# A change to a kernel

A Trainium2 kernel in raw Bass. Each change is traced through the code before it is run; then its result is given, and at the end why.

## The inputs

From the reference program:

~~~python
kernel_name = 'mk_flamingo_gated_d2_seqx_r8_30edf2'
~~~

The reference program's inputs, by name, type and shape:

~~~text
x: float32 [8, 256, 256]
ctx_1024: float32 [8, 64, 128]
g_xattn: float32 [2]
g_ffn: float32 [2]
L0_xattn_Wq: float32 [256, 2048]
L0_xattn_Wk: float32 [128, 2048]
L0_xattn_Wv: float32 [128, 2048]
L0_xattn_Wo: float32 [2048, 256]
L0_xattn_gq: float32 [128]
L0_xattn_gk: float32 [128]
L0_ffn_router_weight: float32 [64, 256]
L0_ffn_e_bias: float32 [64]
L0_ffn_w_gate: float32 [64, 256, 88]
L0_ffn_w_up: float32 [64, 256, 88]
L0_ffn_w_down: float32 [64, 88, 256]
L0_ffn_sh_gate: float32 [256, 88]
L0_ffn_sh_up: float32 [256, 88]
L0_ffn_sh_down: float32 [88, 256]
L1_xattn_Wq: float32 [256, 256]
L1_xattn_bq: float32 [256]
L1_xattn_Wk: float32 [128, 256]
L1_xattn_bk: float32 [256]
L1_xattn_Wv: float32 [128, 256]
L1_xattn_bv: float32 [256]
L1_xattn_Wkv_dca: float32 [128, 512]
L1_xattn_bkv_dca: float32 [512]
L1_xattn_qn_w: float32 [16]
L1_xattn_qn_b: float32 [16]
L1_xattn_kn_w: float32 [16]
L1_xattn_kn_b: float32 [16]
L1_xattn_kn_dca_w: float32 [16]
L1_xattn_kn_dca_b: float32 [16]
L1_xattn_Wo: float32 [256, 256]
L1_xattn_bo: float32 [256]
L1_ffn_gate_weight: float32 [8, 256]
L1_ffn_gate_up_weights: float32 [8, 352, 256]
L1_ffn_down_weights: float32 [8, 256, 176]
L1_ffn_shared_gate_up: float32 [704, 256]
L1_ffn_shared_down: float32 [256, 352]
~~~

## The kernel

This version passes the check below. Parts that the changes do not touch are left out, as marked.

~~~python
from contextlib import ExitStack
import concourse.bass as bass
from concourse import mybir
F32 = mybir.dt.float32
I32 = mybir.dt.int32
ACT = mybir.ActivationFunctionType
ALU = mybir.AluOpType
AX = mybir.AxisListType
P = 128
B, SQ, DIM = 8, 256, 256
SKV, CDIM = 64, 128
T = B * SQ
NT = T // P
G = 4
NG = NT // G
C = DIM // P
H0, D0 = 16, 128
E0, I0, K0 = 64, 88, 8
# ... lines 19 to 24 stand in the diff
FAR = 1e30
EPS0 = 1e-5
EPS1 = 1e-6
class Ring:
    def __init__(self, banks, full, free):
        self.banks, self.full, self.free = banks, full, free
    def end(self):
        return RingEnd(self)
class RingEnd:
    def __init__(self, ring):
        self.ring, self.base, self.even, self.k = ring, 0, 0, 0
    def at(self, before, each=0, i=0):
        assert each % 2 == 0
        self.base, self.even, self.k = before + each * i, before % 2, 0
# ... lines 39 to 42 left out
    def fill(self, pe):
        pos, bank = self._take()
        if not (isinstance(pos, int) and pos < len(self.ring.banks)):
            pe.wait_ge(self.ring.free, pos - len(self.ring.banks) + 1)
        return bank
    def read(self, eng):
        pos, bank = self._take()
        eng.wait_ge(self.ring.full, pos + 1)
        return bank
    def evacuated(self, eng, back=1):
        eng.wait_ge(self.ring.free, self.base + self.k - back + 1)
# ... lines 54 to 57 left out
        self.eng, self.sem, self.base, self.k = eng, sem, 0, 0
    def at(self, base):
        self.base, self.k = base, 0
    def add(self, ins):
        ins.then_inc(self.sem, 1)
        self.k += 1
        return self.k
    def wait(self, k=None):
        self.eng.wait_ge(self.sem, self.base + (self.k if k is None else k))
def flamingo(nc, a, out, stages=4):
    with ExitStack() as ctx:
        def sb(name, shape, dt=F32, scope=ctx):
            return scope.enter_context(nc.sbuf_tensor(name, shape, dt))
        def sem(name):
            return ctx.enter_context(nc.semaphore(name))
        bank = [ctx.enter_context(nc.psum_tensor(f"bank{n}", [P, 512], F32)) for n in range(8)]
        q_ring = Ring([bank[0], bank[1]], sem("q_full"), sem("q_free"))
        s_ring = Ring([bank[2], bank[3]], sem("s_full"), sem("s_free"))
        t_ring = Ring([bank[4], bank[5]], sem("t_full"), sem("t_free"))
        o_banks = [bank[6], bank[7]]
        n_bank = bank[7]
        x = sb("x", [P, NT, DIM])
# ... lines 80 to 85 stand in the diff
        stats = sb("stats", [P, G, 6])
        mv = sb("mv", [P, G, 2])
        var = sb("var", [P, G])
        rstd = sb("rstd", [P, G])
        soft = sb("soft", [P, G, 1024])
        attnT = sb("attnT", [P, 2, 8, P])
        small = sb("small", [P, G, 2, 32])
# ... lines 93 to 97 left out
        before = sb("before", [P, 8, 8])
# ... lines 99 to 103 left out
        spare = sb("spare", [P, E0])
# ... lines 105 to 107 left out
        ctx_rows = sb("ctx_rows", [P, CDIM])
        ctxT = sb("ctxT", [P, 3 * SKV])
# ... lines 110 to 127 left out
        y2_rows = sb("y2_rows", [P, 2, K0 * DIM])
        y2_sum = sb("y2_sum", [P, 2, DIM])
# ... lines 130 to 146 left out
        combine_w = sb("combine_w", [P, G, E1 + 2])
        act_v = soft[:].rearrange("p j n -> p (j n)")[:, 0:2 * FC * P].rearrange("p (b n) -> p b n", b=2)
# ... lines 149 to 176 stand in the diff
        y2 = nc.dram_tensor("y2", (K0 * T + E0 * CAP, DIM), F32, kind="Internal").ap()
        const_ready = sem("const_ready")
# ... lines 179 to 186 left out
        ctx_loaded = sem("ctx_loaded")
        dve_chain = sem("dve_chain")
        wait_done, pe_wait_done, pool_wait_done = sem("wait_done"), sem("pe_wait_done"), sem("pool_wait_done")
        ln_var = sem("ln_var")
        ln_rstd = sem("ln_rstd")
        xn_ready = sem("xn_ready")
# ... lines 193 to 199 left out
        shifted = sem("shifted")
        exp_done = sem("exp_done")
        attn_ready = sem("attn_ready")
        o_full = sem("o_full")
# ... lines 204 to 214 left out
        slot_chain = sem("slot_chain")
# ... lines 216 to 223 left out
        y2_loaded = [sem(f"y2_loaded{q}") for q in range(2)]
        y2_used = sem("y2_used")
# ... lines 226 to 239 stand in the diff
        gate_shifted = sem("gate_shifted")
        gate_exp = sem("gate_exp")
# ... lines 242 to 244 left out
        ctx_d = a["ctx_1024"].rearrange("b s c -> (b s) c")
# ... lines 246 to 248 left out
        Q2, S2, T2 = Q_PREP + Q_STEP * NG - 8, S_PREP + S_STEP * NG - 8, T_PREP + T_STEP * NG - 6
        QR, SR, TR = 2, 2, 4
# ... lines 251 to 257 stand in the diff
        @block.sync
        def _(sp):
            sp.dma_start(x[:, 0:G, :], x_d[:, 0:G, :]).then_inc(x_loaded, 16)
            sp.dma_start(ctx_rows[:], ctx_d[0:P, :]).then_inc(ctx_loaded, 16)
            sp.dma_start(wk[:], a["L0_xattn_Wk"]).then_inc(w1_loaded, 16)
# ... lines 263 to 283 left out
            for e in done1.values():
                sp.wait_ge(e, 1)
            for q in range(4):
# ... lines 287 to 303 stand in the diff
                    sp.dma_start(kn[b0 + MAIN:b0 + SKV, n, :], a["L1_xattn_kn_dca_" + name].partition_broadcast(
                        SKV - MAIN)).then_inc(w3_loaded, 16)
            sp.dma_start(ctx_rows[:], ctx_d[0:P, :]).then_inc(ctx_loaded, 16)
# ... lines 307 to 310 left out
            for q in range(4):
                sp.wait_ge(y_stored[q], 32 * NQ)
            y2_d = y2[0:K0 * T, :].rearrange("(n p k) d -> n p (k d)", p=P, k=K0)
            def load_y2(n, q):
                sp.dma_start(y2_rows[:, q], y2_d[bass.ds(n, 1)].rearrange("n p k -> p (n k)")).then_inc(
# ... lines 316 to 335 stand in the diff
            sp.wait_ge(stored, 16)
        @block.gpsimd
        def _(pool):
            pool.memset(ident[:], 0.0).then_inc(ident_zero, 1)
# ... lines 340 to 348 left out
            pool.affine_select(out=before[:], in_=before[:], compare_op=ALU.is_gt, fill=0.0,
                               base=0, pattern=[[1, 8], [-1, 8]], channel_multiplier=0).then_inc(r_const, 1)
            pool.affine_select(out=ident[:], in_=ident[:], compare_op=ALU.not_equal, fill=1.0,
                               base=0, pattern=[[-1, P]], channel_multiplier=1).then_inc(const_ready, 1)
            def inverse_root(dst, src, n, wanted, done, value):
                pool.wait_ge(wanted, value)
                pool.tensor_tensor(dst, src, neghalf[:, 0:n], ALU.pow).then_inc(done, 1)
# ... lines 356 to 390 left out
                    scatter(i, q)
# ... lines 392 to 402 stand in the diff
                            k_blocks[:, b, c], k1T[:, c, b * SKV:(b + 1) * SKV].unsqueeze(1).to_broadcast([P, 8, SKV]),
                            head_mask[:].unsqueeze(2).to_broadcast([P, 8, SKV]), ALU.mult).then_inc(k_blocks_ready, 1)
            for q in range(4):
                pool.wait_ge(y_stored[q], 32 * NQ)
            pool.memset(head_mask[:], 1.0).then_inc(mask_step, 1)
            pool.wait_ge(mask_step, 1)
            pool.affine_select(out=head_mask[:], in_=head_mask[:], compare_op=ALU.is_ge, fill=0.0, base=0,
                               pattern=[[-D1, 8]], channel_multiplier=1).then_inc(mask_step, 1)
            pool.wait_ge(mask_step, 2)
# ... lines 412 to 421 stand in the diff
            ch = Chain(dve, dve_chain)
            dve.memset(ones[:], 1.0).then_inc(const_ready, 1)
            dve.sem_inc(o_read, 2)
# ... lines 425 to 427 left out
            def layer_norm(m, eps, i=None, dst=xn):
                i = m if i is None else i
                dve.sem_inc(wait_done, 1)
                for j in range(G):
                    ch.add(dve.bn_stats(stats[:, j, :], x[:, G * i + j, :]))
                ch.wait()
                dve.sem_inc(wait_done, 1)
                for j in range(G):
                    ch.add(dve.bn_aggr(mv[:, j, :], stats[:, j, :]))
                ch.wait()
                dve.tensor_scalar(var[:], mv[:, :, 1], eps, None, ALU.add).then_inc(ln_var, 1)
                dve.wait_ge(ln_rstd, m + 1)
                for j in range(G):
                    dve.tensor_scalar(dst[:, j, 0:DIM], x[:, G * i + j, :], mv[:, j, 0:1], rstd[:, j:j + 1],
                                      ALU.subtract, ALU.mult).then_inc(xn_ready, 1)
# ... lines 443 to 487 left out
            LN_CHAIN, K_CHAIN, SOFT_CHAIN = 2 * G, 2, 4 * G
            PREP_CHAIN = LN_CHAIN + K_CHAIN
            STEP_CHAIN = LN_CHAIN + K_CHAIN + SOFT_CHAIN
# ... lines 491 to 661 left out
            def experts(i, last):
                qr.at(Q3, 4, i)
                for q in range(4):
# ... lines 665 to 674 left out
                    for e in range(2):
                        dve.tensor_scalar(y[:, q, e, :], o_banks[q % 2][:, e * DIM:(e + 1) * DIM],
                                          xg[:, q, e, bass.ds(DIM + 8 * i + 2 * q + e, 1)], None,
                                          ALU.mult).then_inc(y_ready if e else idx_ready, 1)
            first_step = 0
            experts(0, False)
# ... lines 681 to 755 stand in the diff
                    ch.add(dve.tensor_reduce(small[:, j, 1, at], v, AX.X, ALU.add))
                ch.wait()
# ... lines 758 to 825 stand in the diff
                def wide_(v):
                    return v.unsqueeze(2).to_broadcast([P, G, E1])
# ... lines 828 to 841 left out
            def products(i, j):
                for p in range(5):
                    dve.wait_ge(s_ring.free, S5 + SM * i + 5 * j + p + 1)
                    b = qr.read(dve)
                    for e in range(2):
                        at = (2 * p + e) * F1
                        ins = dve.scalar_tensor_tensor(
# ... lines 849 to 852 left out
            def mixture(i, last):
# ... lines 854 to 857 left out
                products(i, 1)
# ... lines 859 to 876 stand in the diff
            dve.drain().then_inc(x_done, 1)
        @block.scalar
        def _(act):
            sr, tr, qr = s_ring.end(), t_ring.end(), q_ring.end()
            act.dma_start(gates[:, 0:2], a["g_xattn"].partition_broadcast(P)).then_inc(gates_loaded, 16)
# ... lines 882 to 891 left out
            def kv_evacuate(m):
                act.activation(ctxT[:, 0:P], tr.read(act)[:, 0:P], ACT.Copy).then_inc(t_ring.free, 1)
                act.activation(ctxT[:, P:P + SKV], tr.read(act)[:, 0:SKV], ACT.Copy).then_inc(t_ring.free, 1)
                for p in range(8):
                    b = sr.read(act)
                    w = vw[:, m % 2]
                    lo = w[0:SKV, :, p, :]
# ... lines 899 to 963 left out
            def experts(i, last):
                tr.at(T3 + 1, 4, i)
                sr.at(S3, 4, i)
                for q in range(4):
                    act.activation(act_g[:, q % 2, :], sr.read(act)[0:I0, 0:2 * P],
                                   ACT.Silu).then_inc(s_ring.free, 1)
# ... lines 970 to 972 left out
            transposed(0)
# ... lines 974 to 994 stand in the diff
                def attn_out(j):
                    for g in range(2):
                        act.activation(attnT[:, j % 2, 4 * g:4 * g + 4, :], tr.read(act)[:].rearrange(
                            "p (h t) -> p h t", h=4), ACT.Copy).then_inc(t_ring.free, 1)
                def context_out(j):
                    act.activation(c1T[:, j % 2], tr.read(act)[:, 0:DIM].rearrange("p (c t) -> p c t", c=C),
                                   ACT.Copy).then_inc(t_ring.free, 1)
                exponential(0)
                exponential(1)
# ... lines 1004 to 1018 stand in the diff
                for c in range(C):
                    act.activation(xnT[:, c, :], tr.read(act)[:], ACT.Copy).then_inc(t_ring.free, 1)
                for half in range(2):
# ... lines 1022 to 1045 left out
        def _(pe):
# ... lines 1047 to 1123 left out
                def transpose_attn(j):
                    pe.wait_ge(attn_ready, G * i + j + 1)
                    for g in range(2):
                        b = tr.fill(pe)
                        for k in range(4):
                            at = (4 * g + k) * P
                            mm = pe.transpose(b[:, k * P:(k + 1) * P], soft[:, j, at:at + P], ident[:])
                        mm.then_inc(t_ring.full, 1)
# ... lines 1132 to 1220 left out
            transpose_rows(0, 0)
            experts(0, False)
# ... lines 1223 to 1240 stand in the diff
                    for k in range(2):
                        j = 2 * half + k
                        for c in range(C):
# ... lines 1244 to 1260 stand in the diff
                for j in range(G):
                    for c in range(C):
# ... lines 1263 to 1268 stand in the diff
                    for g in range(2):
                        b = tr.fill(pe)
                        for k in range(4):
                            at = (4 * g + k) * P
                            mm = pe.transpose(b[:, k * P:(k + 1) * P], soft[:, j, at:at + P], ident[:])
                        mm.then_inc(t_ring.full, 1)
# ... lines 1275 to 1286 stand in the diff
                    b = tr.fill(pe)
                    for c in range(C):
                        mm = pe.transpose(b[:, c * P:(c + 1) * P], c1[:, j % 2, c * P:(c + 1) * P], ident[:])
                    mm.then_inc(t_ring.full, 1)
# ... lines 1291 to 1319 stand in the diff
                tr.at(T5, TM, i)
                transpose_xn(3 * NG + i)
                for half in range(2):
# ... lines 1323 to 1362 left out
            with pe.Fori(0, NG) as i:
# ... lines 1364 to 1370 stand in the diff
    import numpy as np
# ... lines 1372 to 1375 left out
    laid_out = {name: inputs[name] for name in _INS}
# ... lines 1377 to 1379 left out
    gu = np.asarray(inputs["L1_ffn_gate_up_weights"]).reshape(E1, 2, F1, DIM)
    shared = np.asarray(inputs["L1_ffn_shared_gate_up"]).reshape(2, 2, F1, DIM).transpose(1, 0, 2, 3)
    gu = np.concatenate([gu, shared], axis=0).reshape(5, 2, 2, F1, DIM)
# ... lines 1383 to 1388 stand in the diff
        arrays[f"in_{name}"] = v
        args[name] = nc.dram_tensor(f"in_{name}", v.shape, mybir.dt.from_np(v.dtype), kind="ExternalInput").ap()
# ... lines 1391 to 1394 left out
~~~

## The check

Each version is built for the chip and then run in the instruction-level simulator with its race detector on. The run must end, and the outputs must be finite and agree with the reference within bounds. A version can fail by a data race, a semaphore race, a deadlock, NaN or inf, wrong values, a read of memory that it has not written, or a refusal by the build. The simulator fills memory that was never written with NaN and refuses most reads of bytes that still belong to an earlier tile.

## Change 1, to the kernel above

~~~diff
--- before.py
+++ after.py
@@ -19,6 +19,7 @@
 CAP = 128
 ROW = DIM + E0
 H1, D1, MAIN = 16, 16, 48
+QK = G * H1 + H1
 E1, F1 = 8, 176
 W1 = (E1 + 2) * F1
 FC = -(-W1 // P)
@@ -80,6 +81,7 @@
         ident = sb("ident", [P, P])
         ones = sb("ones", [P, P])
         neghalf = sb("neghalf", [P, 64])
+        newton = sb("newton", [P, 80])
         gates = sb("gates", [P, 4])
         xn = sb("xn", [P, G, DIM])
         xnT = sb("xnT", [P, C, G * P])
@@ -149,28 +151,23 @@
         logits = sb("logits", [P, G * E1])
         rank_t = sb("rank_t", [P, 2, G * E1 * E1])
         gate_s = sb("gate_s", [P, 3, G * E1])
-        is_main = sb("is_main", [P, 2])
         head_mask = sb("head_mask", [P, 8])
-        kv_raw = sb("kv_raw", [P, 2, 2 * DIM])
-        k1 = sb("k1", [P, 3, H1, D1])
-        v1 = sb("v1", [P, 2, H1, D1])
-        k1_stat = sb("k1_stat", [P, 2, H1])
+        qk1 = sb("qk1", [P, QK, D1])
+        qk1_sq = sb("qk1_sq", [P, QK, D1])
+        qk1_stat = sb("qk1_stat", [P, 2, QK])
         k1T = sb("k1T", [P, C, P])
         k_blocks = sb("k_blocks", [P, 2, C, 8, SKV])
-        v_blocks = sb("v_blocks", [P, 2, 8, 2, D1])
-        q1 = sb("q1", [P, G * H1, D1])
-        q1_sq = sb("q1_sq", [P, G * H1, D1])
-        q1_stat = sb("q1_stat", [P, 2, G * H1])
+        v_blocks = sb("v_blocks", [P, 2, 2, 8, 2, D1])
         q1T = sb("q1T", [P, C, G * P])
         c1 = sb("c1", [P, 2, DIM])
         c1T = sb("c1T", [P, 2, C, P])
-        o1 = sb("o1", [P, 2, DIM])
+        ctx1T = sb("ctx1T", [P, 2, 3 * SKV])
         wq1 = sb("wq1", [P, C, DIM])
         wkv1 = sb("wkv1", [P, 2, 2 * DIM])
         wo1 = sb("wo1", [P, C, DIM])
         bq1 = sb("bq1", [P, DIM])
-        bkv1 = sb("bkv1", [P, 2, 2 * DIM])
-        bo1 = sb("bo1", [P, DIM])
+        bkv1 = sb("bkv1", [P, 2 * DIM])
+        bo1 = sb("bo1", [1, DIM])
         qn = sb("qn", [P, 2, D1])
         kn = sb("kn", [P, 2, D1])
         table = nc.dram_tensor("table", (T + 1, ROW), F32, kind="Internal").ap()
@@ -226,14 +223,13 @@
         w3_loaded = sem("w3_loaded")
         w4_loaded = sem("w4_loaded")
         mask_step = sem("mask_step")
-        masks_ready = sem("masks_ready")
-        k1_var = sem("k1_var")
-        k1_rstd = sem("k1_rstd")
+        combined = sem("combined")
+        combine_step = sem("combine_step")
         k1_ready = sem("k1_ready")
         v1_ready = sem("v1_ready")
         k_blocks_ready = sem("k_blocks_ready")
-        q1_var = sem("q1_var")
-        q1_rstd = sem("q1_rstd")
+        q1_centred = sem("q1_centred")
+        q1_squared = sem("q1_squared")
         q1_ready = sem("q1_ready")
         c1_full = sem("c1_full")
         c1_ready = sem("c1_ready")
@@ -251,7 +247,9 @@
         Q3, S3, T3 = Q2 + QR * NG, S2 + SR * NG, T2 + TR * NG + 1
         NQ = E0 // 8
         Q4, S4, T4 = Q3 + 4 * NQ, S3 + 4 * NQ, T3 + 4 * NQ
-        QA, SA, TA = 6, 8, 20
+        QA, SA, TA = 4, 8, 18
+        W3 = 8 + 2 * 6
+        TF = 6
         Q5, S5, T5 = Q4 + QA * NG, S4 + SA * NG, T4 + TA * NG
         QM, SM, TM = 20, 20, 20
         block = ctx.enter_context(nc.Block())
@@ -287,17 +285,16 @@
                 load_experts(0, q)
             for dst, src in ((wq1[:], a["L1_xattn_Wq"].rearrange("(c p) n -> p c n", p=P)),
                              (wo1[:], a["L1_xattn_Wo"].rearrange("(c p) n -> p c n", p=P)),
-                             (wkv1[:, 0, 0:DIM], a["L1_xattn_Wk"]), (wkv1[:, 0, DIM:2 * DIM], a["L1_xattn_Wv"]),
-                             (wkv1[:, 1, :], a["L1_xattn_Wkv_dca"]),
+                             (wkv1[:, 0, :], a["L1_kv_main"]), (wkv1[:, 1, :], a["L1_xattn_Wkv_dca"]),
                              (bq1[:], a["L1_xattn_bq"].partition_broadcast(P)),
-                             (bo1[:], a["L1_xattn_bo"].partition_broadcast(P)),
-                             (bkv1[:, 0, 0:DIM], a["L1_xattn_bk"].partition_broadcast(P)),
-                             (bkv1[:, 0, DIM:2 * DIM], a["L1_xattn_bv"].partition_broadcast(P)),
-                             (bkv1[:, 1, :], a["L1_xattn_bkv_dca"].partition_broadcast(P)),
+                             (bo1[:], a["L1_xattn_bo"].unsqueeze(0)),
                              (qn[:, 0, :], a["L1_xattn_qn_w"].partition_broadcast(P)),
                              (qn[:, 1, :], a["L1_xattn_qn_b"].partition_broadcast(P))):
                 sp.dma_start(dst, src).then_inc(w3_loaded, 16)
             for b0 in (0, SKV):
+                sp.dma_start(bkv1[b0:b0 + MAIN, :], a["L1_bkv_main"].partition_broadcast(MAIN)).then_inc(w3_loaded, 16)
+                sp.dma_start(bkv1[b0 + MAIN:b0 + SKV, :], a["L1_xattn_bkv_dca"].partition_broadcast(
+                    SKV - MAIN)).then_inc(w3_loaded, 16)
                 for n, name in enumerate(("w", "b")):
                     sp.dma_start(kn[b0:b0 + MAIN, n, :], a["L1_xattn_kn_" + name].partition_broadcast(MAIN)).then_inc(
                         w3_loaded, 16)
@@ -316,20 +313,26 @@
                     y2_loaded[q], 16)
             load_y2(0, 0)
             load_y2(1, 1)
+            def more_y2(i, tiles):
+                for k in range(tiles):
+                    sp.wait_ge(y2_used, G * i + k + 1)
+                    load_y2(G * i + k + 2, k % 2)
+            def next_context(i):
+                sp.wait_ge(t_ring.full, T4 + 1 if i is first_group else T4 + TF + TA * (i - 1) + 1)
+                sp.dma_start(ctx_rows[:], ctx_d[(i + 1) * P:(i + 2) * P, :] if i is first_group else
+                             ctx_d[bass.ds((i + 1) * P, P), :]).then_inc(ctx_loaded, 16)
+            first_group = 0
+            more_y2(0, G)
+            next_context(0)
             sp.dma_start(gu1[:], a["L1_gu"].rearrange("(c p) e g n -> p c e g n", p=P)).then_inc(w4_loaded, 16)
             full = (FC - 1) * P
             sp.dma_start(dn1[:, 0:FC - 1, :], a["L1_down"][0:full, :].rearrange("(f p) n -> p f n", p=P)).then_inc(
                 w4_loaded, 16)
             sp.dma_start(dn1[0:W1 - full, FC - 1, :], a["L1_down"][full:W1, :]).then_inc(w4_loaded, 16)
             sp.dma_start(gate1[:], a["L1_gateT"].rearrange("(c p) e -> p c e", p=P)).then_inc(w4_loaded, 16)
-            def more_y2(i, tiles):
-                for k in range(tiles):
-                    sp.wait_ge(y2_used, G * i + k + 1)
-                    load_y2(G * i + k + 2, k % 2)
-            with sp.Fori(0, NG - 1) as i:
+            with sp.Fori(1, NG - 1) as i:
                 more_y2(i, G)
-                sp.wait_ge(t_ring.full, T4 + TA * i + 2)
-                sp.dma_start(ctx_rows[:], ctx_d[bass.ds((i + 1) * P, P), :]).then_inc(ctx_loaded, 16)
+                next_context(i)
             more_y2(NG - 1, G - 2)
             sp.wait_ge(x_done, 1)
             sp.dma_start(out_d, x[:]).then_inc(stored, 16)
@@ -392,11 +395,21 @@
             with pool.Fori(0, NQ - 1) as i:
                 experts(i, False)
             experts(NQ - 1, True)
-            def attention(i):
-                inverse_root(rstd[:], var[:], G, ln_var, ln_rstd, 2 * NG + i + 1)
-                inverse_root(k1_stat[:, 1, :], k1_stat[:, 0, :], H1, k1_var, k1_rstd, i + 1)
-                inverse_root(q1_stat[:, 1, :], q1_stat[:, 0, :], G * H1, q1_var, q1_rstd, i + 1)
-                pool.wait_ge(t_ring.free, T4 + TA * i + 6)
+            def combine(i):
+                for j in range(G):
+                    r, base = y2_rows[:, j % 2], 4 * (G * i + j)
+                    pool.wait_ge(y2_loaded[j % 2], 16 * (2 * i + j // 2 + 1))
+                    for n, half in enumerate((4 * DIM, 2 * DIM, DIM)):
+                        pool.tensor_tensor(r[:, 0:half], r[:, 0:half], r[:, half:2 * half],
+                                           ALU.add).then_inc(combine_step, 1)
+                        pool.wait_ge(combine_step, base + n + 1)
+                    pool.sem_inc(pool_wait_done, 1)
+                    pool.tensor_scalar(r[:, 0:DIM], r[:, 0:DIM], gates[:, 2:3], None, ALU.mult).then_inc(combine_step, 1)
+                    pool.wait_ge(combine_step, base + 4)
+                    xj = x[:, G * i + j, :]
+                    pool.tensor_tensor(xj, xj, r[:, 0:DIM], ALU.add).then_inc(y2_used, 1)
+            def key_blocks(i):
+                pool.wait_ge(t_ring.free, T4 + TF - 2 + TA * i)
                 for b in range(2):
                     for c in range(C):
                         pool.tensor_tensor(
@@ -412,10 +425,12 @@
             pool.affine_select(out=head_mask[:], in_=head_mask[:], compare_op=ALU.is_ge, fill=0.0, base=D1 - 1,
                                pattern=[[D1, 8]], channel_multiplier=-1).then_inc(mask_step, 1)
             pool.wait_ge(mask_step, 3)
-            with pool.Fori(0, NG) as i:
-                attention(i)
-            with pool.Fori(0, NG) as i:
-                inverse_root(rstd[:], var[:], G, ln_var, ln_rstd, 3 * NG + i + 1)
+            pool.memset(ctx1T[:], 0.0).then_inc(mask_step, 1)
+            combine(0)
+            with pool.Fori(0, NG - 1) as i:
+                combine(i + 1)
+                key_blocks(i)
+            key_blocks(NG - 1)
         @block.vector
         def _(dve):
             qr = q_ring.end()
@@ -681,75 +696,92 @@
             with dve.Fori(1, NQ - 1) as i:
                 experts(i, False)
             experts(NQ - 1, True)
-            def combine(i):
-                for j in range(G):
-                    dve.wait_ge(y2_loaded[j % 2], 16 * (2 * i + j // 2 + 1))
-                    s_ = y2_sum[:, j % 2, :]
-                    ch.add(dve.tensor_reduce(s_, y2_rows[:, j % 2].rearrange("p (k d) -> p d k", k=K0), AX.X,
-                                             ALU.add))
+            def inverse_root(y_, v, n):
+                t = newton[:, 0:n]
+                ch.add(dve.tensor_scalar(y_.bitcast(I32), v.bitcast(I32), 1, None, ALU.logical_shift_right))
+                ch.wait()
+                ch.add(dve.tensor_scalar(y_.bitcast(I32), y_.bitcast(I32), -1.0, float(0x5F3759DF), ALU.mult,
+                                         ALU.add))
+                ch.wait()
+                for _ in range(3):
+                    ch.add(dve.tensor_tensor(t, y_, y_, ALU.mult))
                     ch.wait()
-                    xj = x[:, G * i + j, :]
-                    dve.scalar_tensor_tensor(out=xj, in0=s_, scalar=gates[:, 2:3], in1=xj, op0=ALU.mult,
-                                             op1=ALU.add).then_inc(y2_used, 1)
-                dve.wait_ge(y2_used, G * (i + 1))
-            def norm_of(v, sq, stat, wanted):
-                n = v.shape[1]
-                wide_stat = stat[:, 0, :].unsqueeze(2).to_broadcast([P, n, D1])
-                ch.add(dve.tensor_reduce(stat[:, 0, :], v, AX.X, ALU.add))
-                ch.wait()
-                ch.add(dve.scalar_tensor_tensor(out=v, in0=wide_stat, scalar=-1.0 / D1, in1=v, op0=ALU.mult,
-                                                op1=ALU.add))
-                ch.wait()
-                ch.add(dve.tensor_tensor(sq, v, v, ALU.mult))
-                ch.wait()
-                ch.add(dve.tensor_reduce(stat[:, 0, :], sq, AX.X, ALU.add))
-                ch.wait()
-                dve.tensor_scalar(stat[:, 0, :], stat[:, 0, :], 1.0 / D1, EPS1, ALU.mult,
-                                  ALU.add).then_inc(wanted, 1)
-            def affine_of(v, stat, weights, ready):
-                n = v.shape[1]
-                ch.add(dve.tensor_tensor(v, v, stat[:, 1, :].unsqueeze(2).to_broadcast([P, n, D1]), ALU.mult))
-                ch.wait()
-                ch.add(dve.tensor_tensor(v, v, weights[:, 0, :].unsqueeze(1).to_broadcast([P, n, D1]), ALU.mult))
-                ch.wait()
-                dve.tensor_tensor(v, v, weights[:, 1, :].unsqueeze(1).to_broadcast([P, n, D1]),
-                                  ALU.add).then_inc(ready, 1)
+                    ch.add(dve.scalar_tensor_tensor(out=t, in0=t, scalar=-0.5, in1=v, op0=ALU.mult, op1=ALU.mult))
+                    ch.wait()
+                    ch.add(dve.scalar_tensor_tensor(out=y_, in0=t, scalar=1.5, in1=y_, op0=ALU.add, op1=ALU.mult))
+                    ch.wait()
+            ROOT_CHAIN = 11
+            def over_head(v, n=D1):
+                return v.unsqueeze(2).to_broadcast([P, v.shape[1], n])
+            def normed(i, eps):
+                dve.sem_inc(wait_done, 1)
+                for j in range(G):
+                    ch.add(dve.bn_stats(stats[:, j, :], x[:, G * i + j, :]))
+                ch.wait()
+                dve.sem_inc(wait_done, 1)
+                for j in range(G):
+                    ch.add(dve.bn_aggr(mv[:, j, :], stats[:, j, :]))
+                ch.wait()
+                ch.add(dve.tensor_scalar(var[:], mv[:, :, 1], eps, None, ALU.add))
+                ch.wait()
+                inverse_root(rstd[:], var[:], G)
+                for j in range(G):
+                    dve.tensor_scalar(xn[:, j, :], x[:, G * i + j, :], mv[:, j, 0:1], rstd[:, j:j + 1],
+                                      ALU.subtract, ALU.mult).then_inc(xn_ready, 1)
+            NORMED_CHAIN = 2 * G + 1 + ROOT_CHAIN
+            def project(i, par):
+                b = qr.read(dve)[:].rearrange("p (s h d) -> p s h d", s=2, h=H1)
+                bias = bkv1[:].rearrange("p (s h d) -> p s h d", s=2, h=H1)
+                def values(o, bt, v_):
+                    rows = slice(o * SKV, (o + 1) * SKV)
+                    return dve.tensor_tensor(
+                        v_blocks[rows, par, bt, :, o, :], v_[rows].rearrange("p (q o) d -> p q o d", o=2)[:, :, o, :],
+                        bias[rows, 1].rearrange("p (q o) d -> p q o d", o=2)[:, :, o, :], ALU.add)
+                for o in range(2):
+                    values(o, o, b[:, 1])
+                dve.tensor_tensor(qk1[:, G * H1:QK, :], b[:, 0], bias[:, 0], ALU.add).then_inc(q_ring.free, 1)
+                b = qr.read(dve)[:, 0:DIM].rearrange("p (h d) -> p h d", h=H1)
+                values(0, 1, b)
+                values(1, 0, b).then_inc(q_ring.free, 1)
+                for half in range(2):
+                    dve.tensor_tensor(
+                        qk1[:, 2 * half * H1:2 * (half + 1) * H1, :].rearrange("p (j h) d -> p j (h d)", j=2),
+                        qr.read(dve)[:].rearrange("p (j n) -> p j n", j=2),
+                        bq1[:].unsqueeze(1).to_broadcast([P, 2, DIM]), ALU.add).then_inc(q_ring.free, 1)
+            def centre(i):
+                qr.evacuated(dve)
+                ch.add(dve.tensor_reduce(qk1_stat[:, 0, :], qk1[:], AX.X, ALU.add))
+                ch.wait()
+                dve.scalar_tensor_tensor(out=qk1[:], in0=over_head(qk1_stat[:, 0, :]), scalar=-1.0 / D1, in1=qk1[:],
+                                         op0=ALU.mult, op1=ALU.add).then_inc(q1_centred, 1)
+            def scale(i):
+                dve.wait_ge(q1_squared, i + 1)
+                ch.add(dve.tensor_reduce(qk1_stat[:, 0, :], qk1_sq[:], AX.X, ALU.add))
+                ch.wait()
+                ch.add(dve.tensor_scalar(qk1_stat[:, 0, :], qk1_stat[:, 0, :], 1.0 / D1, EPS1, ALU.mult, ALU.add))
+                ch.wait()
+                inverse_root(qk1_stat[:, 1, :], qk1_stat[:, 0, :], QK)
+                k_, q_ = qk1[:, G * H1:QK, :], qk1[:, 0:G * H1, :]
+                for v, w, lo, ready in ((k_, kn, G * H1, k1_ready), (q_, qn, 0, q1_ready)):
+                    n = v.shape[1]
+                    ch.add(dve.tensor_tensor(v, v, over_head(qk1_stat[:, 1, lo:lo + n]), ALU.mult))
+                    ch.wait()
+                    ch.add(dve.tensor_tensor(v, v, w[:, 0, :].unsqueeze(1).to_broadcast([P, n, D1]), ALU.mult))
+                    ch.wait()
+                    dve.tensor_tensor(v, v, w[:, 1, :].unsqueeze(1).to_broadcast([P, n, D1]),
+                                      ALU.add).then_inc(ready, 1)
+            FRONT_CHAIN = NORMED_CHAIN + 1 + 2 + ROOT_CHAIN + 4
             SPANS = ((0, MAIN), (MAIN, SKV))
-            def kv_attention(i):
-                for swapped in range(2):
-                    for n in range(2):
-                        dve.tensor_tensor(kv_raw[:, n, :], qr.read(dve)[:], bkv1[:, n, :],
-                                          ALU.add).then_inc(q_ring.free, 1)
-                    qr.evacuated(dve)
-                    main = kv_raw[:, 0, :].rearrange("p (h s d) -> p h s d", h=H1, s=2)
-                    last = kv_raw[:, 1, :].rearrange("p (s h d) -> p h s d", h=H1, s=2)
-                    parts = ((v1[:, swapped], 1),) if swapped else ((k1[:, 0], 0), (v1[:, 0], 1))
-                    for dst, s_ in parts:
-                        ch.add(dve.tensor_scalar(k1[:, 1 + s_], main[:, :, s_, :], is_main[:, 0:1], None, ALU.mult))
-                    ch.wait()
-                    for dst, s_ in parts:
-                        ch.add(dve.scalar_tensor_tensor(out=dst, in0=last[:, :, s_, :], scalar=is_main[:, 1:2],
-                                                        in1=k1[:, 1 + s_], op0=ALU.mult, op1=ALU.add))
-                    ch.wait()
-                    if not swapped:
-                        norm_of(k1[:, 0], k1[:, 1], k1_stat, k1_var)
-                for b in range(2):
-                    for o in range(2):
-                        rows = slice(o * SKV, (o + 1) * SKV)
-                        v_ = v1[rows, b ^ o].rearrange("p (q o) d -> p q o d", o=2)[:, :, o, :]
-                        dve.tensor_copy(v_blocks[rows, b, :, o, :], v_).then_inc(v1_ready, 1)
-                dve.wait_ge(k1_rstd, i + 1)
-                affine_of(k1[:, 0], k1_stat, kn, k1_ready)
             def soft_spans(j):
                 s_ = soft[:, j, :].rearrange("p (h k) -> p h k", h=H1)
                 return [(s_[:, :, lo:hi], hi - lo, slice(n * H1, (n + 1) * H1)) for n, (lo, hi) in enumerate(SPANS)]
             def soft2_front(i, j):
+                dve.wait_ge(s_ring.free, S4 + SA * i + 2 * j + 2)
                 for v, n, at in soft_spans(j):
                     ch.add(dve.tensor_reduce(small[:, j, 0, at], v, AX.X, ALU.max))
                 ch.wait()
                 for v, n, at in soft_spans(j):
-                    mx = small[:, j, 0, at].unsqueeze(2).to_broadcast([P, H1, n])
-                    dve.tensor_tensor(v, v, mx, ALU.subtract).then_inc(shifted, 1)
+                    dve.tensor_tensor(v, v, over_head(small[:, j, 0, at], n), ALU.subtract).then_inc(shifted, 1)
             def soft2_back(i, j):
                 dve.wait_ge(exp_done, NT + G * i + j + 1)
                 for v, n, at in soft_spans(j):
@@ -758,68 +790,62 @@
                 ch.add(dve.reciprocal(small[:, j, 1, :], small[:, j, 1, :]))
                 ch.wait()
                 for v, n, at in soft_spans(j):
-                    sm = small[:, j, 1, at].unsqueeze(2).to_broadcast([P, H1, n])
-                    dve.tensor_tensor(v, v, sm, ALU.mult).then_inc(attn_ready, 1)
+                    dve.tensor_tensor(v, v, over_head(small[:, j, 1, at], n), ALU.mult).then_inc(attn_ready, 1)
             def context_out(i, j):
                 dve.wait_ge(c1_full, G * i + j + 1)
                 dve.tensor_copy(c1[:, j % 2, :], o_banks[j % 2][:, 0:DIM]).then_inc(c1_ready, 1)
             def attention_out(i, j):
                 dve.wait_ge(o_full, G * (2 * NG + i) + j + 1)
-                ch.add(dve.tensor_tensor(o1[:, j % 2, :], o_banks[j % 2][:, DIM:2 * DIM], bo1[:], ALU.add))
-                ch.wait()
                 xj = x[:, G * i + j, :]
-                dve.scalar_tensor_tensor(out=xj, in0=o1[:, j % 2, :], scalar=gates[:, 1:2], in1=xj,
+                dve.scalar_tensor_tensor(out=xj, in0=o_banks[j % 2][:, DIM:2 * DIM], scalar=gates[:, 1:2], in1=xj,
                                          op0=ALU.mult, op1=ALU.add).then_inc(o_read, 1)
-            def attention(i):
-                ch.at(ATT_BASE + ATT_CHAIN * i)
-                qr.at(Q4, QA, i)
-                combine(i)
-                layer_norm(2 * NG + i, EPS0, i)
-                kv_attention(i)
-                for half in range(2):
-                    dve.tensor_tensor(
-                        q1[:, 2 * half * H1:2 * (half + 1) * H1, :].rearrange("p (j h) d -> p j (h d)", j=2),
-                        qr.read(dve)[:].rearrange("p (j n) -> p j n", j=2),
-                        bq1[:].unsqueeze(1).to_broadcast([P, 2, DIM]), ALU.add).then_inc(q_ring.free, 1)
-                qr.evacuated(dve)
-                norm_of(q1[:], q1_sq[:], q1_stat, q1_var)
-                dve.wait_ge(q1_rstd, i + 1)
-                affine_of(q1[:], q1_stat, qn, q1_ready)
-                for j in range(G):
-                    dve.wait_ge(s_ring.free, S4 + SA * i + 2 * j + 2)
-                    soft2_front(i, j)
-                    if j:
-                        soft2_back(i, j - 1)
-                    if j == 2:
-                        context_out(i, 0)
-                    if j == 3:
-                        context_out(i, 1)
-                soft2_back(i, G - 1)
+            def attention(i, last):
+                ch.at(ATT_BASE + FRONT_CHAIN + ATT_CHAIN * i)
+                qr.at(Q4 + QA, QA, i)
+                if not last:
+                    dve.wait_ge(y2_used, G * (i + 2))
+                    normed(i + 1, EPS0)
+                soft2_front(i, 0)
+                soft2_front(i, 1)
+                soft2_back(i, 0)
+                if not last:
+                    project(i + 1, (i + 1) % 2)
+                soft2_front(i, 2)
+                soft2_back(i, 1)
+                if not last:
+                    centre(i + 1)
+                soft2_front(i, 3)
+                context_out(i, 0)
+                soft2_back(i, 2)
+                context_out(i, 1)
+                soft2_back(i, 3)
                 attention_out(i, 0)
                 context_out(i, 2)
                 attention_out(i, 1)
+                if not last:
+                    scale(i + 1)
                 context_out(i, 3)
                 attention_out(i, 2)
                 attention_out(i, 3)
-                assert ch.k == ATT_CHAIN, ch.k
-            ATT_BASE = ROUTE_BASE + ROUTE_CHAIN * NG + 4
-            ATT_CHAIN = 54
-            ch.at(ATT_BASE - 4)
+                assert last or ch.k == ATT_CHAIN, ch.k
+            ATT_BASE = ROUTE_BASE + ROUTE_CHAIN * NG + 1
+            ATT_CHAIN = FRONT_CHAIN + 5 * G
+            ch.at(ATT_BASE - 1)
             for q in range(4):
                 dve.wait_ge(y_stored[q], 32 * NQ)
-            dve.wait_ge(w3_loaded, 16 * 20)
-            ch.add(dve.tensor_scalar(is_main[:, 0:1], spare[:, 0:1], float(SKV), float(SKV), ALU.is_ge, ALU.mult))
+            dve.wait_ge(w3_loaded, 16 * W3)
             ch.add(dve.memset(v_blocks[:], 0.0))
             ch.wait()
-            ch.add(dve.tensor_tensor(is_main[:, 1:2], spare[:, 0:1], is_main[:, 0:1], ALU.subtract))
-            ch.wait()
-            ch.add(dve.tensor_scalar(is_main[:, 0:1], is_main[:, 1:2], float(MAIN), None, ALU.is_lt))
-            dve.wait_ge(slot_chain, 1)
-            dve.tensor_scalar(is_main[:, 1:2], is_main[:, 1:2], float(MAIN), None, ALU.is_ge).then_inc(masks_ready, 1)
-            ch.wait()
-            dve.wait_ge(masks_ready, 1)
-            with dve.Fori(0, NG) as i:
-                attention(i)
+            dve.wait_ge(y2_used, G)
+            normed(0, EPS0)
+            qr.at(Q4)
+            project(0, 0)
+            centre(0)
+            scale(0)
+            assert ch.k == 1 + FRONT_CHAIN
+            with dve.Fori(0, NG - 1) as i:
+                attention(i, False)
+            attention(NG - 1, True)
             def gating(i):
                 t0, t1 = rank_t[:, 0, :], rank_t[:, 1, :]
                 lg, mx, sm = gate_s[:, 0, :], gate_s[:, 1, 0:G], gate_s[:, 2, 0:G]
@@ -859,18 +885,18 @@
                 for j in range(G):
                     if j == 2 and not last:
                         dve.wait_ge(t_ring.full, T5 + TM * i + 2)
-                        layer_norm(3 * NG + i + 1, EPS0, i + 1)
+                        normed(i + 1, EPS0)
                     residual(3 * NG + i, j, i, 3)
                     if j + 2 < G:
                         products(i, j + 2)
                 assert last or ch.k == MIX_CHAIN, ch.k
-            MIX_BASE = ATT_BASE + ATT_CHAIN * NG + LN_CHAIN + 1
-            MIX_CHAIN = 5 + 6 + LN_CHAIN
-            ch.at(MIX_BASE - LN_CHAIN - 1)
+            MIX_BASE = ATT_BASE + ATT_CHAIN * NG + NORMED_CHAIN + 1
+            MIX_CHAIN = 5 + 6 + NORMED_CHAIN
+            ch.at(MIX_BASE - NORMED_CHAIN - 1)
             ch.add(dve.memset(combine_w[:, :, E1:E1 + 2], 1.0))
             ch.wait()
             dve.wait_ge(o_read, 2 + 3 * NT)
-            layer_norm(3 * NG, EPS0, 0)
+            normed(0, EPS0)
             with dve.Fori(0, NG - 1) as i:
                 mixture(i, False)
             mixture(NG - 1, True)
@@ -974,21 +1000,33 @@
             with act.Fori(0, NQ - 1) as i:
                 experts(i, False)
             experts(NQ - 1, True)
-            def attention(i):
-                sr.at(S4, SA, i)
-                tr.at(T4, TA, i)
-                act.activation(ctxT[:, 0:P], tr.read(act)[:, 0:P], ACT.Copy).then_inc(t_ring.free, 1)
-                act.activation(ctxT[:, P:P + SKV], tr.read(act)[:, 0:SKV], ACT.Copy).then_inc(t_ring.free, 1)
+            def front(i):
+                b = tr.read(act)
+                for kind, (lo, hi) in enumerate(((0, MAIN), (MAIN, SKV))):
+                    dst = ctx1T[:, kind, :].rearrange("p (b k) -> p b k", b=3)
+                    src = b[:, 0:P].rearrange("p (b k) -> p b k", b=2)
+                    act.activation(dst[:, 0:2, lo:hi], src[:, :, lo:hi], ACT.Copy)
+                    ins = act.activation(dst[:, 2, lo:hi], src[:, 0, lo:hi], ACT.Copy)
+                ins.then_inc(t_ring.free, 1)
                 for c in range(C):
                     act.activation(xnT[:, c, :], tr.read(act)[:], ACT.Copy).then_inc(t_ring.free, 1)
-                for c in range(C):
-                    act.activation(k1T[:, c, :], tr.read(act)[:, 0:P], ACT.Copy).then_inc(t_ring.free, 1)
+            def squares(i):
+                act.wait_ge(q1_centred, i + 1)
+                act.activation(qk1_sq[:], qk1[:], ACT.Square).then_inc(q1_squared, 1)
+            def scores_in(i):
+                act.activation(k1T[:], tr.read(act)[:, 0:C * P].rearrange("p (c t) -> p c t", c=C),
+                               ACT.Copy).then_inc(t_ring.free, 1)
                 for c in range(C):
                     act.activation(q1T[:, c, :], tr.read(act)[:], ACT.Copy).then_inc(t_ring.free, 1)
                 for j in range(G):
                     for c in range(C):
                         act.activation(soft[:, j, c * 512:(c + 1) * 512], sr.read(act)[:], ACT.Copy,
                                        scale=float(D1) ** -0.5).then_inc(s_ring.free, 1)
+            def attention(i, last):
+                sr.at(S4 + SA, SA, i)
+                tr.at(T4 + TF, TA, i)
+                if not last:
+                    front(i + 1)
                 def exponential(j):
                     act.wait_ge(shifted, NT + 2 * (G * i + j) + 2)
                     act.activation(soft[:, j, :], soft[:, j, :], ACT.Exp).then_inc(exp_done, 1)
@@ -1004,15 +1042,26 @@
                 attn_out(0)
                 exponential(2)
                 attn_out(1)
+                if not last:
+                    squares(i + 1)
                 exponential(3)
+                context_out(0)
                 attn_out(2)
-                context_out(0)
+                context_out(1)
                 attn_out(3)
-                context_out(1)
                 context_out(2)
                 context_out(3)
-            with act.Fori(0, NG) as i:
-                attention(i)
+                if not last:
+                    scores_in(i + 1)
+            act.wait_ge(mask_step, 4)
+            sr.at(S4)
+            tr.at(T4)
+            front(0)
+            squares(0)
+            scores_in(0)
+            with act.Fori(0, NG - 1) as i:
+                attention(i, False)
+            attention(NG - 1, True)
             def mixture(i):
                 sr.at(S5, SM, i)
                 tr.at(T5, TM, i)
@@ -1223,18 +1272,17 @@
             with pe.Fori(1, NQ - 1) as i:
                 experts(i, False)
             experts(NQ - 1, True)
-            def attention(i):
-                qr.at(Q4, QA, i)
-                sr.at(S4, SA, i)
-                tr.at(T4, TA, i)
+            def front(i):
                 pe.wait_ge(ctx_loaded, 16 * (NG + i + 1))
-                for _ in range(2):
-                    pe.transpose(tr.fill(pe)[:, 0:P], ctx_rows[:], ident[:]).then_inc(t_ring.full, 1)
+                pe.transpose(tr.fill(pe)[:, 0:P], ctx_rows[:], ident[:]).then_inc(t_ring.full, 1)
                 tr.evacuated(pe)
                 for swapped in range(2):
-                    for n in range(2):
-                        pe.matmul(qr.fill(pe)[:], ctxT[:, swapped * SKV:swapped * SKV + P], wkv1[:, n, :],
-                                  start=True, stop=True).then_inc(q_ring.full, 1)
+                    b = qr.fill(pe)[:, 0:DIM] if swapped else qr.fill(pe)[:]
+                    for kind in range(2):
+                        w = wkv1[:, kind, :]
+                        mm = pe.matmul(b, ctx1T[:, kind, swapped * SKV:swapped * SKV + P],
+                                       w[:, DIM:2 * DIM] if swapped else w, start=(kind == 0), stop=(kind == 1))
+                    mm.then_inc(q_ring.full, 1)
                 transpose_xn(2 * NG + i)
                 for half in range(2):
                     b = qr.fill(pe)
@@ -1244,17 +1292,21 @@
                             mm = pe.matmul(b[:, k * DIM:(k + 1) * DIM], xnT[:, c, j * P:(j + 1) * P], wq1[:, c, :],
                                            start=(c == 0), stop=(c == C - 1))
                     mm.then_inc(q_ring.full, 1)
+            def scores1(i):
                 pe.wait_ge(k1_ready, i + 1)
+                b = tr.fill(pe)
                 for c in range(C):
-                    pe.transpose(tr.fill(pe)[:, 0:P], k1[:, 0, 8 * c:8 * c + 8, :].rearrange("p h d -> p (h d)"),
-                                 ident[:]).then_inc(t_ring.full, 1)
+                    at = G * H1 + 8 * c
+                    mm = pe.transpose(b[:, c * P:(c + 1) * P], qk1[:, at:at + 8, :].rearrange("p h d -> p (h d)"),
+                                      ident[:])
+                mm.then_inc(t_ring.full, 1)
                 pe.wait_ge(q1_ready, i + 1)
                 for c in range(C):
                     b = tr.fill(pe)
                     for j in range(G):
                         at = j * H1 + 8 * c
                         mm = pe.transpose(b[:, j * P:(j + 1) * P],
-                                          q1[:, at:at + 8, :].rearrange("p h d -> p (h d)"), ident[:])
+                                          qk1[:, at:at + 8, :].rearrange("p h d -> p (h d)"), ident[:])
                     mm.then_inc(t_ring.full, 1)
                 tr.evacuated(pe)
                 pe.wait_ge(k_blocks_ready, 4 * (i + 1))
@@ -1263,6 +1315,12 @@
                         pe.matmul(sr.fill(pe)[:], q1T[:, c, j * P:(j + 1) * P],
                                   k_blocks[:, j // 2, c].rearrange("p h k -> p (h k)"), start=True,
                                   stop=True).then_inc(s_ring.full, 1)
+            def attention(i, last):
+                qr.at(Q4 + QA, QA, i)
+                sr.at(S4 + SA, SA, i)
+                tr.at(T4 + TF, TA, i)
+                if not last:
+                    front(i + 1)
                 place = {}
                 def transpose_attn(j):
                     pe.wait_ge(attn_ready, NT + 2 * (G * i + j) + 2)
@@ -1275,12 +1333,11 @@
                     place["a", j] = tr.k
                 def contexts(j):
                     tr.evacuated(pe, tr.k - place["a", j] + 1)
-                    if j == 0:
-                        pe.wait_ge(v1_ready, 4 * (i + 1))
                     pe.wait_ge(o_read, G * (2 * NG + i) + j + 1)
                     for p in range(8):
                         mm = pe.matmul(o_banks[j % 2][:, 32 * p:32 * (p + 1)], attnT[:, j % 2, p, :],
-                                       v_blocks[:, j // 2, p].rearrange("p o d -> p (o d)"), start=True, stop=True)
+                                       v_blocks[:, i % 2, j // 2, p].rearrange("p o d -> p (o d)"), start=True,
+                                       stop=True)
                     mm.then_inc(c1_full, 1)
                 def transpose_context(j):
                     pe.wait_ge(c1_ready, G * i + j + 1)
@@ -1291,29 +1348,37 @@
                     place["c", j] = tr.k
                 def output(j):
                     tr.evacuated(pe, tr.k - place["c", j] + 1)
+                    b = o_banks[j % 2][:, DIM:2 * DIM]
                     for c in range(C):
-                        mm = pe.matmul(o_banks[j % 2][:, DIM:2 * DIM], c1T[:, j % 2, c, :], wo1[:, c, :],
-                                       start=(c == 0), stop=(c == C - 1))
-                    mm.then_inc(o_full, 1)
+                        pe.matmul(b, c1T[:, j % 2, c, :], wo1[:, c, :], start=(c == 0), stop=False)
+                    pe.matmul(b, ones[0:1, 0:P], bo1[:], start=False, stop=True).then_inc(o_full, 1)
                 transpose_attn(0)
                 transpose_attn(1)
                 contexts(0)
+                transpose_context(0)
+                contexts(1)
                 transpose_attn(2)
-                contexts(1)
-                transpose_context(0)
-                transpose_attn(3)
                 output(0)
                 transpose_context(1)
                 contexts(2)
+                transpose_attn(3)
                 output(1)
                 transpose_context(2)
                 contexts(3)
                 output(2)
                 transpose_context(3)
                 output(3)
-            pe.wait_ge(w3_loaded, 16 * 20)
-            with pe.Fori(0, NG) as i:
-                attention(i)
+                if not last:
+                    scores1(i + 1)
+            pe.wait_ge(w3_loaded, 16 * W3)
+            qr.at(Q4)
+            sr.at(S4)
+            tr.at(T4)
+            front(0)
+            scores1(0)
+            with pe.Fori(0, NG - 1) as i:
+                attention(i, False)
+            attention(NG - 1, True)
             def mixture(i):
                 qr.at(Q5, QM, i)
                 sr.at(S5, SM, i)
@@ -1364,7 +1429,7 @@
                 mixture(i)
 _INS = ["x", "ctx_1024", "g_xattn", "g_ffn", "L0_xattn_Wq", "L0_xattn_Wk", "L0_xattn_Wv", "L0_xattn_Wo",
         "L0_xattn_gq", "L0_xattn_gk", "L0_ffn_e_bias", "L0_ffn_w_down", "L0_ffn_sh_down",
-        "L1_xattn_Wq", "L1_xattn_bq", "L1_xattn_Wk", "L1_xattn_bk", "L1_xattn_Wv", "L1_xattn_bv",
+        "L1_xattn_Wq", "L1_xattn_bq",
         "L1_xattn_Wkv_dca", "L1_xattn_bkv_dca", "L1_xattn_qn_w", "L1_xattn_qn_b", "L1_xattn_kn_w",
         "L1_xattn_kn_b", "L1_xattn_kn_dca_w", "L1_xattn_kn_dca_b", "L1_xattn_Wo", "L1_xattn_bo"]
 def kernel(**inputs):
@@ -1383,6 +1448,9 @@
     laid_out["L1_gu"] = gu.transpose(4, 0, 2, 1, 3).reshape(DIM, 5, 2, 2 * F1)
     down = np.asarray(inputs["L1_ffn_down_weights"]).transpose(0, 2, 1).reshape(E1 * F1, DIM)
     laid_out["L1_down"] = np.concatenate([down, np.asarray(inputs["L1_ffn_shared_down"]).T], axis=0)
+    for name, parts in (("L1_kv_main", ("L1_xattn_Wk", "L1_xattn_Wv")), ("L1_bkv_main", ("L1_xattn_bk", "L1_xattn_bv"))):
+        kv = np.concatenate([np.asarray(inputs[p]) for p in parts], axis=-1)
+        laid_out[name] = kv.reshape(-1, H1, 2, D1).transpose(0, 2, 1, 3).reshape(kv.shape)
     laid_out["L1_gateT"] = np.asarray(inputs["L1_ffn_gate_weight"]).T
     for name, v in laid_out.items():
         v = np.ascontiguousarray(v)
~~~

### Trace

1. The diff hunk by hunk.
 - Constants: `QK = G * H1 + H1` = 80; `QA, SA, TA = 4, 8, 18`; `W3 = 8 + 2 * 6`; `TF = 6`.
 - SBUF: `newton`, `qk1`, `qk1_sq`, `qk1_stat` and `ctx1T` are new; `v_blocks` gains a parity axis; `bkv1` and `bo1` change shape; `kv_raw`, `k1`, `v1`, `q1`, `o1` and `is_main` go.
 - Semaphores: `combined`, `combine_step`, `q1_centred` and `q1_squared` are new; the var/rstd pairs and `masks_ready` go.
 - SP: new weight loads; `next_context`; the w4 loads move later.
 - Pool: `combine` and `key_blocks`; no inverse roots for layer 1.
 - DVE: Newton root, `normed`, `project`, `centre`, `scale`, pipelined `attention`, and `normed` in the mixture.
 - ACT and PE: `front`, `squares`, `scores_in`/`scores1`; new order inside `attention`; bias by a K=1 matmul.
 - Host: `L1_kv_main` and `L1_bkv_main`.

2. Space. Added bytes per partition: newton 320, qk1 5120, qk1_sq 5120, stat 640, v_blocks 4096, ctx1T 1536, bkv1 2048 = 18880. Removed: 8+4096+3072+2048+128+2048+4096+4096+512+2048+4096 = 26248. The sum of these tensors shrinks.

3. w3 count. The tuple list has 8 entries: wq1, wo1, two wkv1, bq1, bo1, two qn. Each `b0` adds 2 bkv1 and 4 kn. 8+12 = 20 = W3.

4. Ring counts. Q: two kv banks and two q halves = 4. T: `front` 1+2, `scores1` 1+2, so TF = 6; the body adds 8 attn + 4 context = 12, so 18. Over NG=4: 6 + 3·18 + 12 = 72 = TA·NG. S: 8 + 3·8 = 32. T5 and S5 are met exactly. All offsets (4, 6, 18, 8) are even, so bank parity holds.

5. Does ACT take t banks in PE's order? PE: front 3, a0, a1, c0, a2, c1, a3, c2, c3, then scores 3. ACT: front, attn_out 0, 1, context 0, attn 2, context 1, attn 3, context 2, 3, `scores_in`. They agree.

6. Pool's wait `T4 + TF - 2 + TA * i`. For i=0 it is T4+4: front's 3 frees plus k1T. For i=1 the k1T copy is the 16th in the block based at T4+6, giving T4+22 = T4+4+18. Correct. Rewriting k_blocks after that wait is safe: ACT has already drained every score bank of the preceding group.

7. DVE chain. `inverse_root` adds 2+9 = 11. `normed` adds 4+4+1+11 = 20. `centre` adds 1 and `scale` 2+11+4 = 17, so FRONT = 38, matching the formula 20+1+2+11+4. Each softmax tile adds 2+3 = 5, so ATT_CHAIN = 58. The prologue ends at ATT_BASE+38; three full trips and a last one of 20 end at ATT_BASE+232 = ATT_BASE+58·4. The mixture starts there. `MIX_CHAIN` replaces 8 by 20 consistently.

8. Pool `combine`. The row has 8 blocks of 256; adds of halves 1024, 512, 256 leave the sum in columns 0:256. `base = 4*(G*i+j)` and waits base+1..3, then base+4, fence each read after write. The last add increments `y2_used`; SP reloads `r` only after `y2_used >= G*i+k+1`. Tile 4 waits 16·3 on q=0, and tiles 0, 2, 4 are the three loads of q 0. At the end `more_y2(3, 2)` loads tiles 14 and 15. GpSimd touches no PSUM here.

9. Is Pool's read of `gates[:, 2:3]` or `x` ordered? The lines that make the gate columns and the scatter's waits are left out. The printed ones show DVE's expert products incrementing `y_ready`, after DVE's layer 0 work on `x`, and Pool waiting `y_stored` before `combine`. The printed lines show no unordered access. DVE then waits `y2_used, G` before `normed(0)` and `G * (i + 2)` before `normed(i + 1)`, which covers group i+1 exactly. Attention output writes the other group's rows.

10. SP progress. `more_y2(0, 4)` needs only `combine(0)` and loads tiles 2..5. `next_context(0)` waits T4+1, the context transpose of `front(0)`, which PE issues before needing xn. For i=1 the value is T4+7, the first fill of `front(1)`, issued at the start of attention(0). `combine(2)` needs tiles 10 and 11 after that; `front(1)` does not depend on `combine(2)`. No cycle. `first_group = 0` makes `i is first_group` true only for the Python call.

11. Can the start of attention deadlock? PE `front(i+1)` fills two q banks, transposes xn, then waits for q frees. DVE reaches `project(i+1)` after `soft2_back(i, 0)`, which needs exponential 0. ACT does its front (transposes already issued) and then exponential 0. That closes. Next, ACT exp 2 needs front 2, after `project`; `squares` needs `centre`, after back 1 (exp 1 done); exp 3 needs front 3, which follows `centre`. PE a2 needs back 2, after `context_out(i, 0)`, whose `c1_full` came before. `contexts(2)` needs `attention_out(i, 0)`, after back 3, which needs only exp 3; `output(0)` is already issued. `scale` precedes `context_out(i, 3)` and needs only `squares`. The order runs.

12. PSUM banks 6 and 7. `contexts(0)` writes bank 6; `transpose_context(0)` waits `c1_ready` before `output(0)` writes bank 6 again. `contexts(1)` uses bank 7. `contexts(2)` waits o_read 4(8+i)+3; with the initial 2, that is one read of this group, `attention_out(0)`. `contexts(3)` needs the second. No engine pair shares a bank at once. The accumulation in `output` starts at c=0 and ends with the bias matmul, with no other write to that bank between, so the has_written rule in the Trainium skill's PSUM page is kept. K=1 operands `ones[0:1, 0:P]` and `bo1` both start at partition 0.

13. Double-buffer reuse. attnT[0] is rewritten after a2, issued behind `contexts(0)`; attnT[1] after a3, behind `contexts(1)`. c1T[0] is rewritten after c2, behind `output(0)`; c1T[1] after c3, behind `output(1)`. c1[0] is rewritten after `c1_full` of tile 2, behind `transpose_context(0)`. The tensor engine page says matmuls complete in order, which closes these.

14. `v_blocks` has lost `v1_ready`. DVE writes it in `project`; `centre` waits for the last q free; PE waits `k1_ready, i + 1` before that group's contexts. Parity (i+1)%2 is disjoint from the i%2 being read. The map is `values(o, o)` unswapped and (0,1), (1,0) swapped, equal to the old `b ^ o`. The zero memset is followed by `ch.wait()`.

15. `qk1`: `project(i+1)` overwrites it after `soft2_front(i, 0)` waited on score frees, which follow PE's transposes. `qk1_sq` is written after `q1_centred` and read after `q1_squared`. `ctx1T` is zeroed before ACT's `mask_step, 4`; zeros outside each kind's rows make the two matmuls select main or DCA weights. The third 64-column block repeats batch 0, so the swapped slice is batch 1, batch 0.

16. Host layout: the old view was (h s d) over [Wk|Wv]; the new transpose gives (s h d), as `project` reads it. The bias follows.

17. Newton root. The shift is on its own; the subtraction runs in fp32 on int32 values near 1e9, rounding by up to some tens of units in the mantissa field, about 1e-5 relative. Three Newton steps then reach fp32 accuracy. 1.5 - 0.5·v·y² is formed correctly. Every step waits. `newton` holds 80 = QK. The Vector page puts bit operations on raw bits and arithmetic in fp32, and the two are separate instructions.

18. `soft` is rewritten by `scores_in(i+1)` after ACT has read all a3 banks, so transposes and DVE scaling are over. `xn` is rewritten by `normed(i+1)` after `project(i)` saw the q matmuls. The final output waits `x_done`, behind all of these.

19. Weighing. No printed line yields a fault. The riskiest new access is PE's read of `v_blocks` without its own semaphore, closed by `pe.wait_ge(k1_ready, i + 1)`. What remains is Pool's read of `gates` and `x`, whose ordering partly rests on lines left out, and builder acceptance of the int32 shift. The forecast is a pass.

Verdict before the run: it passes the check (chance of passing: 80 in 100).

### Result

The version passed the check.

## Why change 1 passed

A near version deadlocked:

~~~text
DeadlockException: Deadlock detected!
simulate(): machine quiescent with 11 timeline(s) still parked — deadlock:
  Core 0: DVE waits for PL, PL waits for DVE.
  The program has branches, so an instruction said to be still to come may never run.
  Core 0: DVE is stuck at I-2265 (TensorScalarPtr, kernel.py:458): ln_rstd (Sem121) is 8 and must be >= 13. PL I-700 (TensorTensor, kernel.py:358) would add 1, but PL is stuck at it.
  Core 0: PL is stuck at I-700 (TensorTensor, kernel.py:358): ln_var (Sem120) is 9 and must be >= 13. DVE I-2557 (TensorScalarPtr, kernel.py:455) would add 1, but comes 129 instructions after I-2265, where DVE is stuck.
[cut]
~~~

From that version to this one:

~~~diff
--- before.py
+++ after.py
@@ -432,6 +432,4 @@
                 key_blocks(i)
             key_blocks(NG - 1)
-            with pool.Fori(0, NG) as i:
-                inverse_root(rstd[:], var[:], G, ln_var, ln_rstd, 3 * NG + i + 1)
         @block.vector
         def _(dve):
@@ -888,16 +886,16 @@
                     if j == 2 and not last:
                         dve.wait_ge(t_ring.full, T5 + TM * i + 2)
-                        layer_norm(3 * NG + i + 1, EPS0, i + 1)
+                        normed(i + 1, EPS0)
                     residual(3 * NG + i, j, i, 3)
                     if j + 2 < G:
                         products(i, j + 2)
                 assert last or ch.k == MIX_CHAIN, ch.k
-            MIX_BASE = ATT_BASE + ATT_CHAIN * NG + LN_CHAIN + 1
-            MIX_CHAIN = 5 + 6 + LN_CHAIN
-            ch.at(MIX_BASE - LN_CHAIN - 1)
+            MIX_BASE = ATT_BASE + ATT_CHAIN * NG + NORMED_CHAIN + 1
+            MIX_CHAIN = 5 + 6 + NORMED_CHAIN
+            ch.at(MIX_BASE - NORMED_CHAIN - 1)
             ch.add(dve.memset(combine_w[:, :, E1:E1 + 2], 1.0))
             ch.wait()
             dve.wait_ge(o_read, 2 + 3 * NT)
-            layer_norm(3 * NG, EPS0, 0)
+            normed(0, EPS0)
             with dve.Fori(0, NG - 1) as i:
                 mixture(i, False)
~~~

It holds because no wait on the LayerNorm handshake is left without its increments. After the change, neither attention's `normed` nor Pool raises `ln_var` or `ln_rstd` for layer 1. The counts therefore stop at 2·NG = 8.

The mixture was the place most easily broken. In the near version it still called `layer_norm(3 * NG, EPS0, 0)`. That call raises `ln_var` once, to 9, then waits `dve.wait_ge(ln_rstd, m + 1)` = 13. Pool waits `ln_var` for `3 * NG + i + 1` = 13 at i=0. The message shows exactly this: `ln_rstd` is 8 and must be 13, and `ln_var` is 9 and must be 13. The gap of 4 is the four attention norms that moved to `normed`. In the earlier kernel, DVE's `layer_norm(2 * NG + i, EPS0, i)` raised `ln_var` those four times, and Pool's `inverse_root(rstd[:], var[:], G, ln_var, ln_rstd, 2 * NG + i + 1)` raised `ln_rstd` as often.

This version calls `normed(0, EPS0)` and `normed(i + 1, EPS0)`, which compute `rstd` on DVE with `inverse_root(rstd[:], var[:], G)`, and drops Pool's last loop. `NORMED_CHAIN` = 20 replaces `LN_CHAIN` = 8 in `MIX_BASE` and `MIX_CHAIN`, so the `dve_chain` waits still match. The deciding rule comes from the code and the message: a wait needs a value that the remaining increments can reach.

On a chip. No chip run of this version is shown, and a pass in the simulator leaves that open.

The trace in hindsight. The forecast was right. Step 7 came nearest to the deciding place, recounting the mixture chain (20 for 8), but no step counted `ln_var` and `ln_rstd` after attention stopped raising them. Step 1 only lists that Pool has no layer 1 roots.

Step 9 rested on left-out lines for `gates` and `x`. The pass settles, for the simulator, that doubt and the builder's acceptance of the int32 shift.

To carry over. When some callers of a cross-engine handshake with absolute counts move to a local computation, recount every remaining wait on both semaphores, including those in later phases, and check that each value is still reachable.
